# A change to a kernel

A Trainium2 kernel in raw Bass. Each change is traced through the code before it is run; then its result is given, and at the end why.

## The inputs

From the reference program:

~~~python
kernel_name = 'mk_decoder_postln_d1_seqx_r4_461b4e'
~~~

The reference program's inputs, by name, type and shape:

~~~text
x: float32 [8, 256, 256]
ctx_1024: float32 [8, 256, 256]
L0_attn_diff: float32 [4, 256, 256]
L0_attn_h_in_proj_w: float32 [1024, 256]
L0_attn_h_conv_w: float32 [512, 4]
L0_attn_h_conv_b: float32 [512]
L0_attn_h_x_proj_w: float32 [48, 512]
L0_attn_h_dt_proj_w: float32 [512, 16]
L0_attn_h_dt_proj_b: float32 [512]
L0_attn_h_A_log: float32 [512, 16]
L0_attn_h_D_param: float32 [512]
L0_attn_h_out_proj_w: float32 [256, 512]
L0_attn_d_in_proj_w: float32 [1024, 256]
L0_attn_d_conv_w: float32 [512, 4]
L0_attn_d_conv_b: float32 [512]
L0_attn_d_x_proj_w: float32 [48, 512]
L0_attn_d_dt_proj_w: float32 [512, 16]
L0_attn_d_dt_proj_b: float32 [512]
L0_attn_d_A_log: float32 [512, 16]
L0_attn_d_D_param: float32 [512]
L0_attn_d_out_proj_w: float32 [256, 512]
L0_xattn_Wq: float32 [256, 256]
L0_xattn_bq: float32 [256]
L0_xattn_Wk: float32 [256, 256]
L0_xattn_bk: float32 [256]
L0_xattn_Wv: float32 [256, 256]
L0_xattn_bv: float32 [256]
L0_xattn_Wo: float32 [256, 256]
L0_xattn_bo: float32 [256]
L0_xattn_W1: float32 [256, 1024]
L0_xattn_b1: float32 [1024]
L0_xattn_W2: float32 [1024, 256]
L0_xattn_b2: float32 [256]
L0_xattn_ln1_g: float32 [256]
L0_xattn_ln1_b: float32 [256]
L0_xattn_ln2_g: float32 [256]
L0_xattn_ln2_b: float32 [256]
L0_ffn_router_w: float32 [160, 256]
L0_ffn_expert_bias: float32 [160]
L0_ffn_w_gate: float32 [160, 128, 256]
L0_ffn_w_down: float32 [160, 256, 128]
L0_ffn_w_gate_shared: float32 [128, 256]
L0_ffn_w_down_shared: float32 [256, 128]
~~~

## The kernel

This version passes the check below. Parts that the changes do not touch are left out, as marked.

~~~python
import concourse.bass as bass
from concourse import mybir
from contextlib import ExitStack
import numpy as np
FP32 = mybir.dt.float32
BF16 = mybir.dt.bfloat16
I32 = mybir.dt.int32
U8 = mybir.dt.uint8
U32 = mybir.dt.uint32
ACT = mybir.ActivationFunctionType
ALU = mybir.AluOpType
AX = mybir.AxisListType
P = 128
NB, T, D = 8, 256, 256
NT = NB * T
KD = D // P
QT = T // P
DI = 512
NC = DI // P
NS = 16
# ... lines 21 to 23 left out
NG = 4
SG = NS // NG
NTAU = NG * NC
NDA = 2
NI = 3
NH = 4
# ... lines 30 to 63 left out
        self.sem, self.per = sem, per
    def at(self, b, c, due=False):
        v = b * self.per + c
        return (not isinstance(v, int) or v > 0) if due else v
def decoder_kernel(nc, a, out):
    ctx = ExitStack()
    with ctx:
        def sb(name, shape, dt=FP32):
            return ctx.enter_context(nc.sbuf_tensor(name, shape, dt))
        def ps(name, shape=(P, 512), dt=FP32):
            return ctx.enter_context(nc.psum_tensor(name, list(shape), dt))
        def sig(name, per=1):
            return Sig(ctx.enter_context(nc.semaphore(name)), per)
# ... lines 77 to 82 left out
        w_in = sb("w_in", [P, KD, 2 * DI])
        w_conv = sb("w_conv", [P, NC, TAPS])
        w_tap = sb("w_tap", [P, NC * TAPS, P])
        b_conv = sb("b_conv", [P, NC])
# ... lines 87 to 92 stand in the diff
        w_q = sb("w_q", [P, KD, D])
        w_k = sb("w_k", [P, KD, D])
        w_v = sb("w_v", [P, KD, D])
        w_o = sb("w_o", [P, KD, D])
# ... lines 97 to 107 left out
        ident = sb("ident", [P, P])
        earlier = sb("earlier", [P, P], BF16)
# ... lines 110 to 121 left out
        DA = [ps(f"DA{i}", (P, SG * T)) for i in range(NDA)]
        PB = ps("PB")
        Y = ps("Y")
        QA = ps("QA")
        QF = ps("QF")
# ... lines 127 to 133 stand in the diff
        k_tap = sig("k_tap")
        u_d = sig("u_d")
        gate_d = sig("gate_d")
        xdb_c = sig("xdb_c")
        bc_w = sig("bc_w", 16)
        bc_in = [sig(f"bc_in{i}", 16) for i in range(NG)]
# ... lines 140 to 142 left out
        du_d = sig("du_d")
        decay_d = sig("decay_d", NTAU)
        inflow_d = sig("inflow_d", NTAU)
        scan_d = sig("scan_d", NTAU)
# ... lines 147 to 153 stand in the diff
        out_f, r0_d = sig("out_f"), sig("r0_d")
        x1T_f, x1T_c, qT_f, qT_c = sig("x1T_f"), sig("x1T_c"), sig("qT_f"), sig("qT_c")
        sco_f, max_d, p_d = sig("sco_f"), sig("max_d"), sig("p_d")
        pT_f, pT_c = sig("pT_f"), sig("pT_c")
# ... lines 158 to 172 left out
        acc_st = sig("acc_st", 16)
# ... lines 174 to 180 left out
        a_exp, k_conv = sig("a_exp"), sig("k_conv")
        blank = sig("blank", 16)
        tick = sig("tick").sem
# ... lines 184 to 186 left out
        xin = sb("xin", [P, NC, TAPS - 1 + T])
        hT = sb("hT", [P, KF, T])
        th = sb("th", [P, NC, T])
        u = [sb(f"u{i}", [P, NC, T]) for i in range(2)]
        sz = [sb(f"sz{i}", [P, NC, T]) for i in range(2)]
        dl = [sb(f"dl{i}", [P, NC, T]) for i in range(2)]
        du = [sb(f"du{i}", [P, NC, T]) for i in range(2)]
        xdb = sb("xdb", [XP, T])
        bc_all = sb("bc_all", [P, NG, 2 * SG * T])
        bc = [bc_all[:, i, :].rearrange("p (a n t) -> p a n t", a=2, n=SG) for i in range(NG)]
        inf_all = sb("inf_all", [P, NI, SG, T])
        inf = [inf_all[:, i, :, :] for i in range(NI)]
        hb_all = sb("hb_all", [P, NH, SG, T])
        hb = [hb_all[:, i, :, :] for i in range(NH)]
# ... lines 201 to 204 left out
        kT = sb("kT", [P, KD, T])
        vv = sb("vv", [P, QT, D])
        pe_ = aT
        base2 = sb("base2", [P, QT, D])
# ... lines 209 to 215 stand in the diff
        rs = sb("rs", [P, 4, QT])
        off = sb("off", [P, 4, QT])
        nmx = sb("nmx", [P, QT])
        ssum = sb("ssum", [P, QT])
# ... lines 220 to 233 left out
        hth_l = sz[0][:, 0, :]
        st_l = sz[0][:, 1, 0:72].rearrange("p (n w) -> p n w", w=6)
        mv_l = sz[0][:, 1, 72:96].rearrange("p (n w) -> p n w", w=2)
        rs_l = sz[0][:, 1, 96:108]
        eps_l = sz[0][:, 1, 110:111]
        ad_7 = sz[0][:, 1, 112:128].bitcast(I32).rearrange("p (q k) -> p q k", q=QT)
        x2a_7, base2_7 = dl[0][:, 0:2, :], dl[0][:, 2:4, :]
        x2aT_6, x2aT_7, x2T_7 = du[0][:, 0:2, :], du[0][:, 2:4, :], du[0][:, 0:2, :]
        x2e_7 = th[:, :, :].rearrange("p c t -> p (c t)")[:, 0:QT * XW].rearrange("p (q w) -> p q w", q=QT)
        rows_of = {NB - 3: x2e[1], NB - 2: x2e[0], NB - 1: x2e_7}
# ... lines 244 to 249 stand in the diff
            return tile[:, :].rearrange("p (n t) -> p n t", n=SG)
        def exists(b):
            return not isinstance(b, int) or 0 <= b < NB
        FIRST_CROWDED = NEAR // T
# ... lines 254 to 262 left out
        L5, L6, L7 = NB - 3, NB - 2, NB - 1
# ... lines 264 to 269 left out
        lifted = sz[0][:, 2, 0:P // 2].bitcast(BF16)
# ... lines 271 to 274 left out
        def rows_half(q):
            return slice(q * P, (q + 1) * P)
        def two(ap):
            return ap.rearrange("p (c t) -> p c t", c=2)
        def front_sync(sp):
            for dst, src in ((w_in, "w_in"), (w_conv, "conv_w"), (b_conv, "conv_b"), (w_xp, "w_xp"),
                             (w_dt, "w_dt"), (b_dt, "dt_b"), (a_neg, "A_log"), (d_par, "D")):
                sp.dma_start(whole(dst), a[src]).then_inc(w_mamba.sem, 16)
            def x_load(b):
                if proj_f.at(b - 1, 6, True):
                    sp.wait_ge(proj_f.sem, proj_f.at(b - 1, 9 if b == 1 else 6))
                sp.sem_inc(tick, 1)
                sp.dma_start(xt[:, :, :], a["xT"][:, :, bass.ts(b, T)]).then_inc(xt_in.sem, 16)
            def bc_out(b):
                sp.wait_ge(xdb_c.sem, xdb_c.at(b, 1))
                sp.sem_inc(tick, 1)
                sp.dma_start(bc_dram[b].rearrange("a (n t) -> (a n) t", n=NS), xdb[2 * R:XP, :]).then_inc(bc_w.sem, 16)
            def bc_load(b, g):
                if g == 0:
                    sp.wait_ge(bc_w.sem, bc_w.at(b, 16))
                    sp.sem_inc(tick, 1)
                if outflow_d.at(b - 1, NTAU - NG + g + 1, True):
                    sp.wait_ge(outflow_d.sem, outflow_d.at(b - 1, NTAU - NG + g + 1))
                src = bc_dram[b][:, g * SG * T:(g + 1) * SG * T]
                sp.sem_inc(tick, 1)
                sp.dma_start(bc[g][:, :, :, :].rearrange("p a n t -> p a (n t)"),
                             src.unsqueeze(0).broadcast_to([P, 2, SG * T])).then_inc(bc_in[g].sem, 16)
            def q_load(b):
                if v_f.at(b - 1, 1, True):
                    sp.wait_ge(v_f.sem, v_f.at(b - 1, 1))
                sp.sem_inc(tick, 1)
                sp.dma_start(ct[:, :, :], a["cT"][:, :, bass.ts(b, T)]).then_inc(q_in.sem, 16)
            def c_load(b):
# ... lines 308 to 311 left out
                sp.sem_inc(tick, 1)
                sp.dma_start(x2a[:, :, :], a["c"][bass.ts(b, T), :].rearrange("(q p) d -> p q d", p=P)).then_inc(c_in.sem, 16)
            def residual_load(b, p):
                if res_d.at(b - 2, 1, True):
                    sp.wait_ge(res_d.sem, res_d.at(b - 2, 1))
                sp.sem_inc(tick, 1)
                sp.dma_start(x1[p][:, :, :], a["x"][bass.ts(b, T), :].rearrange("(q p) d -> p q d", p=P)).then_inc(res_in.sem, 16)
            def acc_store(b):
                sp.wait_ge(acc_d.sem, acc_d.at(b, 1))
                sp.sem_inc(tick, 1)
                sp.dma_start(acc_dram[bass.ts(b, T), :].rearrange("(q p) d -> p q d", p=P), acc[:, :, :]).then_inc(acc_st.sem, 16)
# ... lines 323 to 330 left out
            def turn(s, p):
# ... lines 332 to 343 left out
                if exists(s + 1):
                    for g in range(NG):
# ... lines 346 to 350 left out
            def last_c_load():
                sp.wait_ge(decay_d.sem, decay_d.at(L6, NTAU))
                sp.sem_inc(tick, 1)
# ... lines 354 to 358 left out
        def front_gpsimd(pool):
            g = nc.gpsimd
            g.memset(ident[:, :], 0.0).then_inc(k_pool.sem, 1)
# ... lines 362 to 375 left out
            g.affine_select(out=ident[:, :], in_=ident[:, :], compare_op=ALU.not_equal, fill=1.0, base=0,
# ... lines 377 to 379 left out
            def inflow(b, p, t):
                gr, c = t % NG, t // NG
                if t == 0:
                    pool.wait_ge(du_d.sem, du_d.at(b, 1))
                if c == 0:
                    pool.wait_ge(bc_in[gr].sem, bc_in[gr].at(b, 16))
                if scan_go.at(b, t - 1, True):
                    pool.wait_ge(scan_go.sem, scan_go.at(b, t - 1))
                    pool.sem_inc(tick, 1)
                if scan_d.at(b, t - NI + 1, True):
                    pool.wait_ge(scan_d.sem, scan_d.at(b, t - NI + 1))
                g.tensor_tensor(inf[(b * NTAU + t) % NI][:, :, :], bc[gr][:, 0, :, :],
                                du[p][:, c, :].unsqueeze(1).to_broadcast([P, SG, T]), ALU.mult).then_inc(inflow_d.sem, 1)
            def ln_root(b, i):
                pool.wait_ge(stat2[i].sem, stat2[i].at(b, 1))
                pool.sem_inc(tick, 1)
# ... lines 396 to 414 left out
                g.tensor_tensor(x2a[:, :, :], x2a[:, :, :], row(G1), ALU.mult).then_inc(aff1_d.sem, 1)
                pool.wait_ge(aff1_d.sem, aff1_d.at(b, 1))
                g.tensor_tensor(x2a[:, :, :], x2a[:, :, :], row(B1), ALU.add).then_inc(aff1_d.sem, 1)
            def base2_(b):
# ... lines 419 to 424 stand in the diff
                g.tensor_tensor(x2[p], x2[p], row(G2), ALU.mult).then_inc(aff2_d.sem, 1)
            def x1_offset(b, p):
                pool.wait_ge(x1T_f.sem, x1T_f.at(b, 1))
                pool.wait_ge(base_d.sem, base_d.at(b, 2))
                g.tensor_tensor(x1[p][:, :, :], x1[p][:, :, :], row(BB2), ALU.add)
            def scatter(b, p, c):
                if c == 0:
                    pool.wait_ge(addr_d.sem, addr_d.at(b, 1))
                    pool.sem_inc(tick, 1)
# ... lines 434 to 436 left out
            def settle(b):
                pool.wait_ge(scat.sem, scat.at(b, 16 * QT * TOPK))
                pool.sem_inc(settled.sem, 1)
            pool.sem_inc(settled.sem, 1)
# ... lines 441 to 517 left out
            def last_scatter(b, c):
                if c == 0:
                    pool.wait_ge(addr_d.sem, addr_d.at(b, 1))
                    pool.sem_inc(tick, 1)
# ... lines 522 to 558 left out
        def front_scalar(act):
            s = nc.scalar
            def x_in(b, f):
# ... lines 562 to 566 left out
                s.activation(xin[:, 2 * f:2 * f + 2, TAPS - 1:], pair(PB), ACT.Copy).then_inc(proj_c.sem, 1)
# ... lines 568 to 575 left out
            def z_in(b, p, f):
                if f == 0 and y_d.at(b - 2, NC, True):
                    act.wait_ge(y_d.sem, y_d.at(b - 2, NC))
                act.wait_ge(proj_f.sem, proj_f.at(b, f + 5))
                s.activation(sz[p][:, 2 * f:2 * f + 2, :], pair(PB), ACT.Copy).then_inc(proj_c.sem, 1)
            def gates(b, p):
# ... lines 582 to 584 left out
                s.activation(sz[p][:, :, :], sz[p][:, :, :], ACT.Silu).then_inc(gate_d.sem, 1)
                s.activation(u[p][:, :, :], du[p][:, :, :], ACT.Silu).then_inc(u_d.sem, 1)
            def x_proj(b, p):
# ... lines 588 to 592 left out
                s.activation(xdb[:, :], PB[0:XP, 0:T], ACT.Copy).then_inc(xdb_c.sem, 1)
# ... lines 594 to 602 left out
            def softplus(b, p):
# ... lines 604 to 606 left out
                s.activation(th[:, :, :], th[:, :, :], ACT.Exp, scale=-1.0).then_inc(softp.sem, 1)
# ... lines 608 to 610 left out
                act.wait_ge(u_d.sem, u_d.at(b, 1))
                s.activation(du[p][:, :, :], th[:, :, :], ACT.Ln, bias=1.0).then_inc(softp.sem, 1)
            def decay(b, p, t):
                gr, c = t % NG, t // NG
# ... lines 615 to 621 stand in the diff
                s.activation(da[:, :, 0:1], zeros[:, 0:SG].unsqueeze(2), ACT.Copy)
                for n in range(SG):
# ... lines 624 to 629 stand in the diff
            def turned_out():
                act.wait_ge(vo_f.sem, 1)
                s.activation(kT[:, :, :], pair(QA), ACT.Copy)
                s.activation(hs[:, :], QF[:, 0:D], ACT.Copy).then_inc(vo_c.sem, 1)
            def vo_out():
                act.wait_ge(vo_f.sem, 2)
                s.activation(w_v[:, :, :], pair(QA), ACT.Copy)
                s.activation(rows[:, BV, :], QF[:, 0:D], ACT.Copy).then_inc(vo_c.sem, 1)
# ... lines 638 to 642 left out
            def q_(b):
                act.wait_ge(qT_f.sem, qT_f.at(b, 1))
                if b == 0:
                    act.wait_ge(w_rest.sem, 16 * 21)
                    s.activation(ws_d[:, :], ws_d[:, :], ACT.Copy, scale=0.5)
                    s.activation(b_q[:, :], b_q[:, :], ACT.Copy, scale=-SCALE).then_inc(k_tap.sem, 1)
                    act.wait_ge(k_tap.sem, 2)
                for i in range(KD):
                    ins = s.activation(qT[:, i, :], pair(QA)[:, i, :], ACT.Identity, bias=b_q[:, i:i + 1], scale=-SCALE)
                ins.then_inc(qT_c.sem, 1)
            def softmax(b):
                act.wait_ge(max_d.sem, max_d.at(b, 1))
                for i in range(QT):
                    ins = s.activation(pe_[:, i, :], pair(QA)[:, i, :], ACT.Exp, bias=nmx[:, i:i + 1], scale=-1.0,
                                       accum_out=ssum[:, i:i + 1])
                ins.then_inc(p_d.sem, 1)
            def normalise(b, i, src):
                act.wait_ge(root_d[i].sem, root_d[i].at(b, 4))
                for q in range(QT):
                    ins = s.activation(src[:, q, :], src[:, q, :], ACT.Identity, bias=off[:, i, q:q + 1], scale=rs[:, i, q:q + 1])
# ... lines 663 to 669 left out
            def shared(b):
                act.wait_ge(sh_f.sem, sh_f.at(b, 1))
                act.wait_ge(ranked.sem, ranked.at(b, 1))
                s.activation(hth, QA[:, 0:T], ACT.Tanh, scale=0.5).then_inc(sh_c.sem, 1)
            def chosen_exp(b):
                act.wait_ge(pick.sem, pick.at(b, 2))
                s.activation(pr[:, :, :], top[:, :, :], ACT.Exp, scale=-1.0).then_inc(lg_e.sem, 1)
# ... lines 677 to 682 left out
                s.dma_start(rows_, zeros[:, :].bitcast(I32).unsqueeze(1).to_broadcast([P, NOVER, XW])).then_inc(blank.sem, 16)
            act.wait_ge(w_mamba.sem, 16 * 8)
            act.wait_ge(k_pool.sem, 16)
            s.activation(a_neg[:, :, :], a_neg[:, :, :], ACT.Exp).then_inc(a_exp.sem, 1)
# ... lines 687 to 692 stand in the diff
                for f in range(2):
                    act.wait_ge(proj_f.sem, f + 1)
                    s.activation(xin[:, 2 * f:2 * f + 2, TAPS - 1:], pair(FB[f]), ACT.Copy).then_inc(proj_c.sem, 1)
                for f in range(2):
# ... lines 697 to 705 left out
                s.activation(xdb[:, :], PB[0:XP, 0:T], ACT.Copy).then_inc(xdb_c.sem, 1)
# ... lines 707 to 714 left out
                for f in range(2):
                    act.wait_ge(proj_f.sem, f + 8)
                    s.activation(sz[0][:, 2 * f:2 * f + 2, :], pair(FB[1 - f]), ACT.Copy).then_inc(proj_c.sem, 1)
                decay(0, 0, 0)
                decay(0, 0, 1)
                act.wait_ge(proj_c.sem, 8)
                s.activation(sz[0][:, :, :], sz[0][:, :, :], ACT.Silu).then_inc(gate_d.sem, 1)
            first_batch()
# ... lines 723 to 728 stand in the diff
                if exists(s) and s > 0:
                    decay(s, p, 3)
                if exists(s + 1) and s >= 0:
                    z_in(s + 1, 1 - p, 0)
                if exists(s):
                    decay(s, p, 4)
                if 0 <= s < 3:
                    clear_near(s)
                if exists(s):
                    decay(s, p, 5)
                if exists(s - 2):
                    copy_out(s - 2, x2aT_f, QF, fT, x2aT_c)
                if exists(s - 3):
                    chosen_exp(s - 3)
                if exists(s + 1) and s >= 0:
                    z_in(s + 1, 1 - p, 1)
                    gates(s + 1, 1 - p)
# ... lines 746 to 751 stand in the diff
                if exists(s - 2):
                    ffn1(s - 2, 1)
                if exists(s):
                    decay(s, p, 7)
# ... lines 756 to 768 left out
                    dt_proj(s + 1, 1 - p, 0)
                if exists(s - 1):
                    q_(s - 1)
                if exists(s - 2):
# ... lines 773 to 778 stand in the diff
                    decay(s, p, 10)
                if exists(s + 1) and s >= 0:
                    dt_proj(s + 1, 1 - p, 1)
                    softplus(s + 1, 1 - p)
# ... lines 783 to 787 left out
                    softplus_ln(s + 1, 1 - p)
                if exists(s - 1):
                    copy_out(s - 1, pT_f, QA, qT, pT_c)
                if exists(s):
# ... lines 792 to 797 stand in the diff
                    x_in(s + 2, 0)
                if s == -1:
                    decay(0, 0, 2)
                if exists(s):
# ... lines 802 to 822 left out
            def last_eps():
                s.activation(eps_l, zeros[:, 0:1], ACT.Copy, bias=LN_EPS).then_inc(k_tap.sem, 1)
                s.activation(lifted, ident[:, :], ACT.Copy, scale=float(LIFT)).then_inc(k_tap.sem, 1)
# ... lines 826 to 841 left out
            def last_shared(b):
                act.wait_ge(sh_f.sem, sh_f.at(b, 1))
                act.wait_ge(hs_d.sem, hs_d.at(b - 1, 1))
                s.activation(hth_l, Y[:, 0:T], ACT.Tanh, scale=0.5).then_inc(sh_c.sem, 1)
            def x2aT6_out():
                act.wait_ge(x2aT_f.sem, x2aT_f.at(L6, 1))
                s.activation(x2aT_6, two(QA), ACT.Copy).then_inc(x2aT_c.sem, 1)
# ... lines 849 to 854 left out
            def x2T6_out():
                act.wait_ge(x2T_f.sem, x2T_f.at(L6, 1))
                act.wait_ge(sh_f.sem, sh_f.at(L5, 1))
                s.activation(fT[:, :, :], two(QA), ACT.Copy).then_inc(x2T_c.sem, 1)
            def x1T7_out(q):
                act.wait_ge(x1T_f.sem, x1T_f.at(L7, q + 1))
                s.activation(aT[:, :, rows_half(q)], two(A7[q][:, 0:D]), ACT.Copy).then_inc(x1T_c.sem, 1)
            def q7_out(i):
                act.wait_ge(qT_f.sem, qT_f.at(L7, i + 1))
                s.activation(qT[:, i, :], A7[i][:, 0:T], ACT.Identity, bias=b_q[:, i:i + 1], scale=-SCALE).then_inc(qT_c.sem, 1)
            def softmax7(q):
                act.wait_ge(max_d.sem, max_d.at(L7, q + 1))
                s.activation(pe_[:, q, :], A7[q][:, 0:T], ACT.Exp, bias=nmx[:, q:q + 1], scale=-1.0,
                             accum_out=ssum[:, q:q + 1]).then_inc(p_d.sem, 1)
            def pT7_out(q):
                act.wait_ge(pT_f.sem, pT_f.at(L7, q + 1))
                s.activation(qT[:, :, rows_half(q)], two(A7[q][:, 0:T]), ACT.Copy).then_inc(pT_c.sem, 1)
            def x2aT7_out(q):
                act.wait_ge(x2aT_f.sem, x2aT_f.at(L7, q + 1))
                s.activation(x2aT_7[:, :, rows_half(q)], two(A7[q][:, 0:D]), ACT.Copy).then_inc(x2aT_c.sem, 1)
# ... lines 875 to 878 left out
                    c = 2 * f + i
                    ins = s.activation(hT[:, c, :], two(DA1[f % 2])[:, i, :], ACT.Relu, bias=b_1[:, c:c + 1])
                ins.then_inc(h_c.sem, 1)
            def x2T7_out(q):
# ... lines 883 to 888 stand in the diff
                root0(0)
                root0(1)
                last_shared(L5)
                x1T7_out(0)
# ... lines 893 to 928 left out
        def front_tensor(pe):
# ... lines 930 to 953 left out
            def x_proj(b, p):
                pe.wait_ge(u_d.sem, u_d.at(b, 1))
                pe.wait_ge(proj_c.sem, proj_c.at(b, 6))
                for c in range(NC):
                    ins = mm(PB[0:XP, 0:T], w_xp[:, c, :], u[p][:, c, :], start=c == 0, stop=c == NC - 1)
                ins.then_inc(proj_f.sem, 1)
            def dt_proj(b, f):
                if f == 0:
                    pe.wait_ge(xdb_c.sem, xdb_c.at(b, 1))
                else:
                    pe.wait_ge(proj_c.sem, proj_c.at(b, 7))
                for i in range(2):
# ... lines 966 to 981 stand in the diff
                    pe.wait_ge(acc_d.sem, acc_d.at(b - 2, 1))
                elif mg_c.at(b - 1, 1, True):
                    pe.wait_ge(mg_c.sem, mg_c.at(b - 1, 1))
                for q in range(QT):
                    for c in range(NC):
                        ins = mm(pair(QA)[:, q, :], u[p][:, c, q * P:(q + 1) * P], w_out[:, c, :], start=c == 0, stop=c == NC - 1)
                ins.then_inc(out_f.sem, 1)
            def turned(src, bank, filled):
                for q in range(QT):
                    for k in range(KD):
                        ins = tr(pair(bank)[:, k, q * P:(q + 1) * P], src[:, q, k * P:(k + 1) * P], ident[:, :])
# ... lines 993 to 1019 left out
            def vo_turned():
                pe.wait_ge(w_rest.sem, 16 * 21)
                for k in range(KD):
                    for c in range(KD):
                        tr(pair(QA)[:, k, c * P:(c + 1) * P], w_v[:, c, k * P:(k + 1) * P], ident[:, :])
                for k in range(KD):
                    ins = tr(QF[:, k * P:(k + 1) * P], rows[:, BV, k * P:(k + 1) * P], ident[:, :])
                ins.then_inc(vo_f.sem, 1)
            def vo():
# ... lines 1029 to 1032 left out
                for k in range(KD):
                    mm(QF[:, 0:D], hs[:, k * P:(k + 1) * P], w_o[:, k, :], start=k == 0, stop=False)
                mm(QF[:, 0:D], ident[:, :], rows[:, BO, :], start=False, stop=True).then_inc(vo_f.sem, 1)
# ... lines 1036 to 1095 left out
            def shared_out(b):
                pe.wait_ge(hs_d.sem, hs_d.at(b, 1))
                for q in range(QT):
                    ins = mm(pair(QA)[:, q, :], hs[:, q * P:(q + 1) * P], ws_d[:, :], start=True, stop=True)
                ins.then_inc(so_f.sem, 1)
            def rank(b):
                pe.wait_ge(mask_d.sem, mask_d.at(b, 1))
                pe.wait_ge(lg_c.sem, lg_c.at(b, 1))
                pe.wait_ge(msum_d.sem, msum_d.at(b, 1))
                mm(QF[:, 0:NE], earlier[:, :], msk_b[:, 0, :], start=True, stop=False)
                mm(QF[:, 0:NE], ones[:, :], m_sum[:, :], start=False, stop=True)
                mm(QF[:, NE:2 * NE], earlier[:, :], msk_b[:, 1, :], start=True, stop=False)
                mm(QF[:, NE:2 * NE], ones[:, :], msk_b[:, 0, :], start=False, stop=False)
                mm(QF[:, NE:2 * NE], ones[:, :], m_sum[:, :], start=False, stop=True).then_inc(cum_f.sem, 1)
            def crowded_rank(b):
# ... lines 1111 to 1121 left out
                mm(homed[:, 0:NE], ident[:, :], home[:, :], start=True, stop=False)
# ... lines 1123 to 1134 left out
                for q in range(QT):
                    at = slice(q * NE, (q + 1) * NE)
                    if q > 0:
                        mm(homed[:, at], ident[:, :], home[:, :], start=True, stop=False)
# ... lines 1139 to 1144 left out
            def first_batch():
# ... lines 1146 to 1166 left out
                for c in range(NC):
                    ins = mm(PB[0:XP, 0:T], w_xp[:, c, :], u[0][:, c, :], start=c == 0, stop=c == NC - 1)
# ... lines 1169 to 1177 left out
                    projected(FB[1 - f], f + 2)
            first_batch()
            def turn(s, p):
                if exists(s - 1):
# ... lines 1182 to 1203 stand in the diff
                    sum_(s, 2)
                if exists(s - 2):
                    ffn1(s - 2, 0)
                if exists(s):
                    sum_(s, 3)
                if exists(s + 1) and s >= 0:
                    x_proj(s + 1, 1 - p)
# ... lines 1211 to 1217 stand in the diff
                    ffn1(s - 2, 2)
                if exists(s + 1) and s >= 0:
                    dt_proj(s + 1, 0)
                if exists(s - 1):
# ... lines 1222 to 1227 stand in the diff
                    sum_(s, 5)
                    sum_(s, 6)
                if s == 0:
                    vo()
                if exists(s - 1):
                    scores(s - 1)
                if exists(s + 1) and s >= 0:
                    dt_proj(s + 1, 1)
                if exists(s - 2):
                    ffn2(s - 2, range(0, 3))
                if exists(s):
                    sum_(s, 7)
                if exists(s - 2):
                    ffn2(s - 2, range(3, 6))
                if exists(s):
# ... lines 1243 to 1253 stand in the diff
                if exists(s):
                    v_(s)
                    sum_(s, 9)
                    sum_(s, 10)
                if exists(s + 2) and s > -2:
                    in_proj(s + 2, 0)
                if exists(s):
                    sum_(s, 11)
# ... lines 1262 to 1267 stand in the diff
                if exists(s + 2) and s > -2:
                    conv_(s + 2, 0)
                if exists(s - 2) and s < L7:
                    shared(s - 2)
                if exists(s):
                    sum_(s, 13)
                if exists(s - 2):
                    router(s - 2)
            def out7(c):
                if c == 0:
                    pe.wait_ge(outflow_d.sem, outflow_d.at(L7, NTAU - 1))
                pe.wait_ge(y_d.sem, y_d.at(L7, c + 1))
                for q in range(QT):
                    ins = mm(A7[q][:, 0:D], u[1][:, c, rows_half(q)], w_out[:, c, :], start=c == 0, stop=c == NC - 1, skip_group_check=True)
                    if c == NC - 1:
                        ins.then_inc(out_f.sem, 1)
            def turned7(q, src, filled):
                for k in range(KD):
                    ins = tr(A7[q][:, k * P:(k + 1) * P], src[:, q, k * P:(k + 1) * P], ident[:, :])
# ... lines 1287 to 1295 left out
            def scores7(q):
                pe.wait_ge(qT_c.sem, qT_c.at(L7, KD))
                for k in range(KD):
                    ins = mm(A7[q][:, 0:T], qT[:, k, rows_half(q)], kT[:, k, :], start=k == 0, stop=k == KD - 1)
# ... lines 1300 to 1303 left out
            def merge7(q):
                pe.wait_ge(pT_c.sem, pT_c.at(L7, q + 1))
                for k in range(KD):
                    ins = mm(A7[q][:, 0:D], qT[:, k, rows_half(q)], vv[:, k, :], start=k == 0, stop=k == KD - 1)
# ... lines 1308 to 1322 left out
            def ffn2_7(q):
                pe.wait_ge(h_c.sem, h_c.at(L7, 4))
                for k in range(KF):
                    ins = mm(A7[q][:, 0:D], hT[:, k, rows_half(q)], w_2[:, k, :], start=k == 0, stop=k == KF - 1)
# ... lines 1327 to 1330 left out
            def last_router(b, q):
# ... lines 1332 to 1337 left out
                mm(QF[:, at], ident[:, :], b_r[:, :], start=True, stop=False)
# ... lines 1339 to 1343 left out
                for k in range(KD):
                    ins = mm(QF[:, at], x2T_[:, k, rows_half(q)], w_r[:, k, :], start=False, stop=k == KD - 1)
                if q == QT - 1:
                    ins.then_inc(lg_c.sem, 1)
            def x2aT6():
                pe.wait_ge(aff1_d.sem, aff1_d.at(L6, 2))
                pe.wait_ge(mg_c.sem, mg_c.at(L6, 1))
                for q in range(QT):
                    for k in range(KD):
                        ins = tr(two(QA)[:, k, rows_half(q)], x2a[:, q, k * P:(k + 1) * P], ident[:, :])
# ... lines 1354 to 1365 left out
            def ffn2_6(q):
                pe.wait_ge(h_c.sem, h_c.at(L6, 4))
                for k in range(KF):
                    ins = mm(two(PB)[:, q, :], hT[:, k, rows_half(q)], w_2[:, k, :], start=k == 0, stop=k == KF - 1)
                if q == QT - 1:
                    ins.then_inc(ff_f.sem, 1)
            def x2T6():
                pe.wait_ge(stat1[2].sem, stat1[2].at(L6, step23(L6, 1, 9)))
                for q in range(QT):
                    for k in range(KD):
                        ins = tr(two(QA)[:, k, rows_half(q)], x2[0][:, q, k * P:(k + 1) * P], ident[:, :])
                ins.then_inc(x2T_f.sem, 1)
            def last_shared(b, src):
                if b == L5:
                    pe.wait_ge(y_d.sem, y_d.at(L7, NC))
# ... lines 1381 to 1384 left out
                for k in range(KD):
                    ins = mm(Y[:, 0:T], ws_g[:, k, :], src[:, k, :], start=k == 0, stop=k == KD - 1)
                ins.then_inc(sh_f.sem, 1)
            def last_shared_out(b):
                pe.wait_ge(hs_d.sem, hs_d.at(b, 1))
                for q in range(QT):
                    ins = mm(pair(Y)[:, q, :], hs[:, q * P:(q + 1) * P], ws_d[:, :], start=True, stop=True)
                ins.then_inc(so_f.sem, 1)
            def tail():
                sum_(L7, 14)
                x2aT6()
                out7(0)
# ... lines 1397 to 1402 stand in the diff
                last_shared(L5, fT)
                x1T7(0)
                crowded_rank(L5)
                x1T7(1)
# ... lines 1407 to 1441 left out
        def front_vector(dve):
# ... lines 1443 to 1445 left out
            v.tensor_copy(home[:, :], iota_i[0]).then_inc(k_conv.sem, 1)
            v.tensor_copy(slot0[:, :], iota_i[1]).then_inc(k_conv.sem, 1)
            v.tensor_copy(pairs[:, :], pairs_i).then_inc(k_conv.sem, 1)
            dve.wait_ge(k_conv.sem, 3)
# ... lines 1450 to 1456 stand in the diff
            def softplus_max(b, p):
                v.scalar_tensor_tensor(dl[p][:, :, :], dl[p][:, :, :], 0.0, du[p][:, :, :], ALU.max, ALU.add).then_inc(lost.sem, 1)
            def delta(b, p):
                dve.wait_ge(lost.sem, lost.at(b, 2))
# ... lines 1461 to 1464 left out
            def scan(b, t):
                dve.wait_ge(decay_d.sem, decay_d.at(b, t + 1))
                dve.wait_ge(inflow_d.sem, inflow_d.at(b, t + 1))
                dve.sem_inc(scan_go.sem, 1)
# ... lines 1469 to 1471 left out
            def outflow(b, t):
                if sum_d.at(b, t - NH + 1, True):
                    dve.wait_ge(sum_d.sem, sum_d.at(b, t - NH + 1))
                dve.wait_ge(scan_d.sem, scan_d.at(b, t + 1))
                v.tensor_tensor(hb[t % NH][:, :, :], states(DA[t % NDA]), bc[t % NG][:, 1, :, :],
# ... lines 1477 to 1487 stand in the diff
                    dve.wait_ge(vo_c.sem, 2)
                v.tensor_tensor(vv[:, :, :], pair(PB), rows[:, BV, :].unsqueeze(1).to_broadcast([P, QT, D]), ALU.add).then_inc(v_c.sem, 1)
            def moments(i, src, b):
                for q in range(QT):
                    v.bn_stats(stats[:, i, q, :], src[:, q, :]).then_inc(stat1[i].sem, 1)
                dve.wait_ge(stat1[i].sem, stat1[i].at(b, QT))
                dve.sem_inc(tick, 1)
# ... lines 1495 to 1517 left out
            def ln2(b, p):
# ... lines 1519 to 1522 left out
                v.tensor_tensor(x2[p], pair(QF), base2[:, :, :], ALU.add).then_inc(ff_c.sem, 1)
# ... lines 1524 to 1534 left out
            def shared(b):
                dve.wait_ge(sh_c.sem, sh_c.at(b, 1))
                v.scalar_tensor_tensor(hs[:, :], hth, 1.0, QA[:, 0:T], ALU.add, ALU.mult).then_inc(hs_d.sem, 1)
            def shared_out(b, p):
                dve.wait_ge(so_f.sem, so_f.at(b, 1))
                if acc_st.at(b - 1, 16, True):
                    dve.wait_ge(acc_st.sem, acc_st.at(b - 1, 16))
                dve.wait_ge(norm_d[3].sem, norm_d[3].at(b, 1))
                v.tensor_tensor(acc[:, :, :], pair(QA), x2[p], ALU.add).then_inc(acc_d.sem, 1)
            def choose(b, lg):
                dve.wait_ge(lg_c.sem, lg_c.at(b, 1))
                dve.sem_inc(tick, 1)
                for q in range(QT):
                    v.max(top[:, q, :], lg[:, q, :]).then_inc(pick.sem, 1)
                for q in range(QT):
                    dve.wait_ge(pick.sem, pick.at(b, q + 1))
                    dve.sem_inc(tick, 1)
# ... lines 1552 to 1578 left out
            def address(b):
# ... lines 1580 to 1583 left out
                dve.sem_inc(ranked.sem, 1)
# ... lines 1585 to 1632 left out
            def turn(s, p):
# ... lines 1634 to 1690 left out
                    ln2(s - 2, p)
                if exists(s):
                    scan(s, 12)
                    v_(s)
# ... lines 1695 to 1706 stand in the diff
                    outflow(s, 14)
                    scan(s, 15)
                    outflow(s, 15)
            def ln0_last():
# ... lines 1711 to 1759 left out
            def ln23_last(b, qs):
# ... lines 1761 to 1763 left out
                if b == L6:
# ... lines 1765 to 1767 left out
                    for q in qs:
                        v.tensor_tensor(x2_[:, q, :], two(PB)[:, q, :], base2[:, q, :], ALU.add).then_inc(st.sem, 1)
# ... lines 1770 to 1805 left out
            def last_shared(b):
                dve.wait_ge(sh_c.sem, sh_c.at(b, 1))
                v.scalar_tensor_tensor(hs[:, :], hth_l, 1.0, Y[:, 0:T], ALU.add, ALU.mult).then_inc(hs_d.sem, 1)
            def last_shared_out(b):
                dve.wait_ge(so_f.sem, so_f.at(b, 1))
                dve.wait_ge(acc_st.sem, acc_st.at(b - 1, 16))
                if b == L5:
                    dve.wait_ge(norm_d[3].sem, norm_d[3].at(b, 1))
                v.tensor_tensor(acc[:, :, :], pair(Y), rows_of[b][:, :, 0:D], ALU.add).then_inc(acc_d.sem, 1)
# ... lines 1815 to 1856 left out
        sz_flat = [t[:, :, :].rearrange("p c t -> p (c t)") for t in sz]
# ... lines 1858 to 1871 left out
        few = iter(range(BASE + 2 * NBLK, NG * 2 * SG * T, 16))
# ... lines 1873 to 1891 left out
        both = sz_flat[0][:, 7 * P + 64:7 * P + 80].rearrange("p (s a) -> p s a", a=2)
# ... lines 1893 to 1955 left out
        def experts_gpsimd(pool):
            g = nc.gpsimd
            last = last_filled(pool)
            def scatter(i, s_, half):
                pool.wait_ge(pid_d.sem, pid_d.at(i, s_ // PAIR + 1))
                pool.wait_ge(dn_c.sem, dn_c.at(i, s_ + 1))
                pool.sem_inc(tick, 1)
# ... lines 1963 to 1969 left out
        def experts_tensor(pe):
            mm = nc.tensor.matmul
            last = last_filled(pe)
            def turned(i, s_):
# ... lines 1974 to 1976 left out
                for k in range(KD):
                    ins = nc.tensor.transpose(XT[s_ % 2][:, k * P:(k + 1) * P], xg[s_][:, k * P:(k + 1) * P], ident[:, :])
# ... lines 1979 to 2005 left out
        def experts_scalar(act):
# ... lines 2007 to 2013 left out
            def weighted(i, s_):
# ... lines 2015 to 2018 left out
                s.activation(ys[s_][:, :], DN[s_ % 2][:, 0:D], ACT.Identity, scale=both[:, s_, 0:1]).then_inc(dn_c.sem, 1)
# ... lines 2020 to 2138 left out
        S = [PB, QA, QF]
        def combine_sync(sp, last):
            sp.wait_ge(acc_st.sem, acc_st.at(NB - 1, 16))
            for s_ in range(UNROLL):
                sp.wait_ge(y_sc[s_].sem, y_sc[s_].at(last, 16))
                sp.sem_inc(tick, 1)
# ... lines 2145 to 2159 left out
        def combine_tensor(pe):
            for t in range(NTILE):
# ... lines 2162 to 2167 left out
                for k in range(TOPK // 2):
                    nc.tensor.matmul(bank[:, 0:D], ident[:, :], Y8[i][:, k * D:(k + 1) * D], start=k == 0, stop=False)
                nc.tensor.matmul(bank[:, 0:D], ident[:, :], ac[i][:, :], start=False, stop=True).then_inc(sum_f.sem, 1)
# ... lines 2171 to 2265 left out
~~~

## The check

Each version is built for the chip and then run in the instruction-level simulator with its race detector on. The run must end, and the outputs must be finite and agree with the reference within bounds. A version can fail by a data race, a semaphore race, a deadlock, NaN or inf, wrong values, a read of memory that it has not written, or a refusal by the build. The simulator fills memory that was never written with NaN and refuses most reads of bytes that still belong to an earlier tile.

## Change 1, to the kernel above

~~~diff
--- before.py
+++ after.py
@@ -87,6 +87,7 @@
         w_xp = sb("w_xp", [P, NC, XP])
         w_dt = sb("w_dt", [R, DI])
         b_dt = sb("b_dt", [P, NC])
+        d_tap = sb("d_tap", [P, NC, P])
         a_neg = sb("a_neg", [P, NC, NS])
         d_par = sb("d_par", [P, NC])
         w_out = sb("w_out", [P, NC, D])
@@ -127,7 +128,6 @@
         w_mamba = sig("w_mamba")
         w_rest = sig("w_rest")
         k_pool = sig("k_pool")
-        k_scaled = sig("k_scaled")
         xt_in = sig("xt_in", 16)
         proj_f = sig("proj_f", 9)
         proj_c = sig("proj_c", 8)
@@ -147,7 +147,7 @@
         scan_go = sig("scan_go", NTAU)
         outflow_d = sig("outflow_d", NTAU)
         sum_d = sig("sum_d", NTAU)
-        y_du = sig("y_du", NC)
+        yt_c, yb_f = sig("yt_c", NC), sig("yb_f", NC)
         y_d = sig("y_d", NC)
         q_in, c_in, res_in = sig("q_in", 16), sig("c_in", 16), sig("res_in", 16)
         v_f, v_c, kT_f, kT_c = sig("v_f"), sig("v_c"), sig("kT_f"), sig("kT_c")
@@ -209,7 +209,8 @@
         x2a = sb("x2a", [P, QT, D])
         x2 = [x2e[i][:, :, 0:D] for i in range(2)]
         hs = sb("hs", [P, T])
-        acc = sb("acc", [P, QT, D])
+        yt = hs
+        acc = base2
         stats = sb("stats", [P, 4, QT, 6])
         mv = sb("mv", [P, 4, QT, 2])
         ve = sb("ve", [P, 4, QT])
@@ -244,6 +245,7 @@
         ad_of = {NB - 3: ad_i[1], NB - 2: ad_i[0], NB - 1: ad_7}
         fresh, grown = xt[:, 0, 0:NE], xt[:, 1, 0:NE]
         full, used = xin[:, 0, 0:NE], xin[:, 1, 0:1]
+        YT = Y[:, 0:T]
         def pair(bank):
             return bank[:, :].rearrange("p (c t) -> p c t", c=2)
         def states(tile):
@@ -419,6 +421,9 @@
                 pool.wait_ge(aff1_d.sem, aff1_d.at(b, 2))
                 if ff_c.at(b - 1, 1, True):
                     pool.wait_ge(ff_c.sem, ff_c.at(b - 1, 1))
+                if b < L6 and acc_st.at(b - 1, 16, True):
+                    pool.wait_ge(acc_st.sem, acc_st.at(b - 1, 16))
+                pool.sem_inc(tick, 1)
                 g.tensor_tensor(base2[:, :, :], x2a[:, :, :], row(B2), ALU.add).then_inc(aff1_d.sem, 1)
             def ln2_affine(b, p):
                 pool.wait_ge(norm_d[2].sem, norm_d[2].at(b, 1))
@@ -615,7 +620,7 @@
                 if t == 0:
                     act.wait_ge(dl_d.sem, dl_d.at(b, 1))
                     if isinstance(b, int) and b == 0:
-                        act.wait_ge(k_scaled.sem, 2)
+                        act.wait_ge(k_conv.sem, 4)
                 if outflow_d.at(b, t - NDA + 1, True):
                     act.wait_ge(outflow_d.sem, outflow_d.at(b, t - NDA + 1))
                 da = states(DA[t % NDA])
@@ -624,6 +629,11 @@
                     st = gr * SG + n
                     ins = s.activation(da[:, n, 1:T], dl[p][:, c, 1:T], ACT.Exp, scale=a_neg[:, c, st:st + 1])
                 ins.then_inc(decay_d.sem, 1)
+            def yt_out(b, c):
+                act.wait_ge(sum_d.sem, sum_d.at(b, NG * (c + 1)))
+                if yb_f.at(b, c, True):
+                    act.wait_ge(yb_f.sem, yb_f.at(b, c))
+                s.activation(yt[:, :], YT, ACT.Copy).then_inc(yt_c.sem, 1)
             def copy_out(b, filled, bank, dst, done):
                 act.wait_ge(filled.sem, filled.at(b, 1))
                 s.activation(dst[:, :, :], pair(bank), ACT.Copy).then_inc(done.sem, 1)
@@ -687,6 +697,8 @@
             for c in range(NC):
                 for k in range(TAPS):
                     ins = s.activation(w_tap[:, c * TAPS + k, :], ident[:, :], ACT.Copy, scale=w_conv[:, c, k:k + 1])
+            for c in range(NC):
+                ins = s.activation(d_tap[:, c, :], ident[:, :], ACT.Copy, scale=d_par[:, c:c + 1])
             ins.then_inc(k_tap.sem, 1)
             def first_batch():
                 FB = [PB, QA]
@@ -723,6 +735,7 @@
             def turn(s, p):
                 if exists(s) and s > 0:
                     decay(s, p, 1)
+                    yt_out(s - 1, 3)
                     decay(s, p, 2)
                 if exists(s + 1) and s >= 0:
                     conv_out(s + 1, 1 - p, 1)
@@ -746,6 +759,7 @@
                 if exists(s - 2):
                     ffn1(s - 2, 0)
                 if exists(s):
+                    yt_out(s, 0)
                     decay(s, p, 6)
                 if exists(s + 1) and s >= 0:
                     x_proj(s + 1, 1 - p)
@@ -773,6 +787,7 @@
                     ffn1(s - 2, 3)
                 if exists(s):
                     decay(s, p, 9)
+                    yt_out(s, 1)
                 if s == 0:
                     vo_out()
                 if exists(s):
@@ -792,6 +807,7 @@
                     k_(s)
                     decay(s, p, 12)
                     decay(s, p, 13)
+                    yt_out(s, 2)
                 if exists(s - 2):
                     normalise(s - 2, 2, x2[p])
                 if exists(s + 2) and s > -2:
@@ -883,6 +899,7 @@
                 act.wait_ge(x2T_f.sem, x2T_f.at(L7, q + 1))
                 s.activation(x2T_7[:, :, rows_half(q)], two(A7[q][:, 0:D]), ACT.Copy).then_inc(x2T_c.sem, 1)
             def tail():
+                yt_out(L7, 3)
                 chosen_exp(L5)
                 last_eps()
                 ffn1_6(0)
@@ -966,16 +983,25 @@
                     c = 2 * f + i
                     ins = mm(pair(PB)[:, i, :], w_dt[:, c * P:(c + 1) * P], xdb[0:R, :], start=True, stop=True)
                 ins.then_inc(proj_f.sem, 1)
+            def skip_(b, p, c):
+                if y_d.at(b, c, True):
+                    pe.wait_ge(y_d.sem, y_d.at(b, c))
+                for q in range(QT):
+                    mm(YT[:, rows_half(q)], u[p][:, c, rows_half(q)], d_tap[:, c, :], start=q == 0, stop=False, skip_group_check=True)
             def sum_(b, t):
                 gr, c = t % NG, t // NG
-                if gr == 0:
-                    if y_d.at(b, c, True):
-                        pe.wait_ge(y_d.sem, y_d.at(b, c))
                 pe.wait_ge(outflow_d.sem, outflow_d.at(b, t + 1))
                 for n in range(SG):
-                    ins = mm(Y[:, 0:T], ident[:, :], hb[t % NH][:, n, :],
-                             start=gr == 0 and n == 0, stop=gr == NG - 1 and n == SG - 1, skip_group_check=True)
+                    for q in range(QT):
+                        ins = mm(YT[:, rows_half(q)], hb[t % NH][:, n, rows_half(q)], ident[:, :], is_transpose=True,
+                                 start=False, stop=gr == NG - 1 and n == SG - 1, skip_group_check=True)
                 ins.then_inc(sum_d.sem, 1)
+            def turned_back(b, c):
+                pe.wait_ge(yt_c.sem, yt_c.at(b, c + 1))
+                for q in range(QT):
+                    ins = mm(YT[:, rows_half(q)], yt[:, rows_half(q)], ident[:, :], is_transpose=True,
+                             start=q == 0, stop=True, skip_group_check=True)
+                ins.then_inc(yb_f.sem, 1)
             def out_proj(b, p):
                 pe.wait_ge(y_d.sem, y_d.at(b, NC))
                 if acc_d.at(b - 2, 1, True):
@@ -1182,22 +1208,24 @@
                     sum_(s - 1, 14)
                 if exists(s - 3):
                     shared_out(s - 3)
+                if exists(s - 1):
+                    sum_(s - 1, 15)
                 if exists(s + 1) and s >= 0:
                     conv_(s + 1, 1)
                 if exists(s - 1):
-                    sum_(s - 1, 15)
+                    turned_back(s - 1, 3)
                 if exists(s + 1) and s >= 0:
                     in_proj(s + 1, 2)
                 if exists(s - 3):
                     rank(s - 3)
                 if exists(s):
+                    skip_(s, p, 0)
                     sum_(s, 0)
+                    sum_(s, 1)
                 if exists(s - 1):
                     out_proj(s - 1, 1 - p)
                 if exists(s + 1) and s >= 0:
                     in_proj(s + 1, 3)
-                if exists(s):
-                    sum_(s, 1)
                 if exists(s - 2):
                     x2aT(s - 2)
                 if exists(s):
@@ -1211,7 +1239,7 @@
                 if exists(s - 2):
                     ffn1(s - 2, 1)
                 if exists(s):
-                    sum_(s, 4)
+                    turned_back(s, 0)
                 if s == 0:
                     vo_turned()
                 if exists(s - 2):
@@ -1222,6 +1250,9 @@
                     x1T(s - 1, 1 - p)
                 if exists(s - 2):
                     ffn1(s - 2, 3)
+                if exists(s):
+                    skip_(s, p, 1)
+                    sum_(s, 4)
                 if exists(s - 1):
                     q_(s - 1)
                 if exists(s):
@@ -1243,11 +1274,14 @@
                     k_(s)
                 if exists(s - 2):
                     ffn2(s - 2, range(6, 10))
+                if exists(s):
+                    turned_back(s, 1)
                 if exists(s - 1):
                     pT(s - 1)
                 if exists(s - 2):
                     ffn2(s - 2, range(10, 16))
                 if exists(s):
+                    skip_(s, p, 2)
                     sum_(s, 8)
                 if exists(s - 1):
                     merge(s - 1)
@@ -1262,6 +1296,8 @@
                 if exists(s + 2) and s > -2:
                     in_proj(s + 2, 1)
                 if exists(s):
+                    turned_back(s, 2)
+                    skip_(s, p, 3)
                     sum_(s, 12)
                 if exists(s - 2):
                     x2T(s - 2, p)
@@ -1397,6 +1433,7 @@
                 sum_(L7, 15)
                 out7(1)
                 ffn1_6(0)
+                turned_back(L7, 3)
                 out7(2)
                 out7(3)
                 ffn1_6(1)
@@ -1450,7 +1487,7 @@
             dve.sem_inc(ranked.sem, 1)
             dve.sem_inc(msum_d.sem, 1)
             dve.wait_ge(a_exp.sem, 1)
-            v.tensor_scalar(a_neg[:, :, :], a_neg[:, :, :], -1.0, None, ALU.mult).then_inc(k_scaled.sem, 2)
+            v.tensor_scalar(a_neg[:, :, :], a_neg[:, :, :], -1.0, None, ALU.mult).then_inc(k_conv.sem, 1)
             def softplus(b, p):
                 dve.wait_ge(softp.sem, softp.at(b, 4))
                 v.scalar_tensor_tensor(th[:, :, :], xin[:, :, TAPS - 1:], -1.0, th[:, :, :], ALU.add, ALU.subtract).then_inc(lost.sem, 1)
@@ -1477,11 +1514,8 @@
                                 ALU.mult).then_inc(outflow_d.sem, 1)
             def y(b, p, c):
                 dve.wait_ge(gate_d.sem, gate_d.at(b, 1))
-                dve.wait_ge(sum_d.sem, sum_d.at(b, NG * (c + 1)))
-                v.scalar_tensor_tensor(Y[:, 0:T], u[p][:, c, :], d_par[:, c:c + 1], Y[:, 0:T],
-                                       ALU.mult, ALU.add).then_inc(y_du.sem, 1)
-                dve.wait_ge(y_du.sem, y_du.at(b, c + 1))
-                v.tensor_tensor(u[p][:, c, :], Y[:, 0:T], sz[p][:, c, :], ALU.mult).then_inc(y_d.sem, 1)
+                dve.wait_ge(yb_f.sem, yb_f.at(b, c + 1))
+                v.tensor_tensor(u[p][:, c, :], YT, sz[p][:, c, :], ALU.mult).then_inc(y_d.sem, 1)
             def v_(b):
                 dve.wait_ge(v_f.sem, v_f.at(b, 1))
                 if isinstance(b, int) and b == 0:
@@ -1695,12 +1729,13 @@
                     outflow(s, 12)
                 if exists(s + 1):
                     delta_u(s + 1, 1 - p)
+                if exists(s):
+                    y(s, p, 2)
                 if exists(s - 2):
                     ln3(s - 2, p)
                 if exists(s - 1):
                     ln1(s - 1)
                 if exists(s):
-                    y(s, p, 2)
                     scan(s, 13)
                     outflow(s, 13)
                     scan(s, 14)
~~~

### Trace

1. The hunks in order.
- `d_tap [P, NC, P]` FP32 is added: 4·128·4 = 2048 B per partition.
- `k_scaled` goes. `y_du` becomes `yt_c`, `yb_f`, both `NC` per batch.
- `acc` loses its own 2048 B and aliases `base2`; `yt` aliases `hs`; `YT = Y[:, 0:T]`.
- Pool `base2_` gains a wait on `acc_st` for `b < L6`.
- `decay(0,…,0)` waits `k_conv` 4.
- Scalar gains `yt_out`, the `d_tap` fills and the calls for c = 0..3.
- Tensor gains `skip_` and `turned_back`; `sum_` becomes accumulating transposes; several sums move.
- Vector scales `a_neg` under `k_conv`; `y` becomes one multiply; `y(s, p, 2)` moves before `ln3`.

2. Space and semaphores. `d_tap` adds 2048 B, and the removed `acc` [P, 2, 256] FP32 gives back 2·256·4 = 2048 B: net zero. Two semaphores leave and two arrive.

3. Is `d_tap` written before its first read? Scalar waits `w_mamba` 16·8, whose eight loads include `(d_par, "D")`, and `k_pool` 16 for `ident`. The `k_tap` increment now sits on the last `d_tap` copy. Scalar's queue is strict FIFO, so `k_tap` 1 covers `w_tap` as well as `d_tap`. Tensor's own `k_tap` wait is in omitted lines, but the conv needs `w_tap` under the same count and comes before `skip_(0, 0, 0)`. `q_` still sees 2 only after its own second increment.

4. `k_conv`: three conversions reach 3, Vector waits 3, then the scale takes it to 4. Could an earlier increment meet the value 4? The only printed increments are those three and the scale, all on Vector. The count agrees with `wait_ge(k_conv.sem, 3)`.

5. Arithmetic of the new sum. `skip_` gives `u[:, c, half].T @ diag(D)`: partition = time, column = channel. With `start=q == 0`, q=0 clears the bits of bank Y on all four quadrants, and q=1 finds them clear and overwrites, setting them. Each `hb` half, transposed against `ident`, lands at the same [time, channel]. Over 4 groups of 4 states that is 16 additions per half. `turned_back` transposes `yt[:, half]` to [channel, time half], q=0 clearing and q=1 overwriting. Then `y` multiplies by `sz`. This equals (sum + D·u)·silu(z).

6. Does a transpose with `start=False` add? The Trainium skill's PSUM page says a transpose of 1- or 2-byte elements never accumulates. `hb`, `yt` and `ident` are all default FP32, and the same page says an fp32 transpose sets its bits and confines "never adds" to the narrow ones. The 4-byte form therefore adds. The input and output dtypes match. The page does not show the simulator's own treatment, so a small risk stays.

7. Bank Y accesses, c = 0, batch s: `skip_` waits `y_d(s, 0)`, so all Vector reads of batch s-1 are done. Sums 0..3 follow in order. `yt_out` waits `sum_d` 4 and reads. `turned_back` waits `yt_c` 1 before writing. `y` waits `yb_f` 1. `skip_` c=1 waits `y_d` 1. Each change of engine has a semaphore. In the tail, `last_shared(L5)` waits `y_d(L7, NC)`.

8. Is `u[p][:, c, :]` stable for `skip_`? `y` overwrites it only after `yb_f(c+1)`, which follows `skip_(c)` on Tensor. Its first write is covered by `u_d`, waited in `x_proj`. Closed.

9. `hs` as `yt`. In turn s Tensor runs `shared_out(s-3)`, which reads `hs`, and then `sum_(s-1, 15)`. `yt_out(s-1, 3)` waits for that sum, so the write follows the read. `turned_back(s-1, 3)` and those for c = 0, 1, 2 of batch s read it next. `shared(s-2)` on Tensor comes after `turned_back(s, 2)`, and Vector writes `hs` only through `sh_f` → `sh_c`. Turn 0: `vo_turned` follows `turned_back(0, 0)`, `turned_out` waits `vo_f` 1, `vo` reads before `sum_(0, 7)`, and `yt_out(0, 1)` waits `sum_d` 8. In the tail `turned_back(L7, 3)` precedes `last_shared(L5)`. No overlap.

10. `acc` as `base2`. Vector `shared_out(b-1)` writes it in turn b+2 and a DMA reads it. `base2_(b)` waits `acc_st(b-1)`: b=0 gives 0 and no wait, b=1 gives 16, b=5 gives 80. `ln2(b)` reads it in turn b+2, Vector then waits for that read's `ff_c`, and `shared_out(b)` writes in turn b+3. For b=6 there is no wait, but Pool has already passed 80 at b=5, so the store of `acc(4)` is complete. Then `last_shared_out(L5)` writes `acc` while `ln23_last(L6)` must have read `base2`. That Vector order stands in lines left out, so it stays open.

11. Can the `acc_st` wait hang Pool? The call site of `base2_` and the place of `acc_store` in Sync's turn are left out. The store of `s-3` waits for Vector's `shared_out(s-3)` in turn s, and `base2_(s-2)` is consumed by `ln2(s-2)` before `scan(s, 12)`, which leaves a window. Nothing printed closes a cycle.

12. Scheduling of the new waits, middle turn.
- c=0: `yt_out(s, 0)` needs `sum_3`. Before it Tensor needs x2aT output, already issued by Scalar. `turned_back(s, 0)` sits behind `x_proj(s+1)` and `ffn1(1)`, whose Scalar producers `gates` and `ffn1(0)` precede `yt_out`.
- c=1: before `sum_7` Tensor needs `qT_c`, `proj_c` 7 and `h_c`, all issued on Scalar before `decay(9)`. `decay(9)` needs outflow 7, which needs sum 3 only.
- c=2: `yt_out` follows `decay(13)`, which needs outflow 11. Sum 11 sits behind `v_` and `in_proj(s+2, 0)`, whose `PB` release is Vector's `v_`, before the moved `y`.

13. Does the moved `y(s, p, 2)` block? It now needs `turned_back(s, 2)`, behind `in_proj(s+2, 1)`, which needs Scalar `x_in(s+2, 0)`, behind `normalise(s-2, 2)`. That normalise depends on `ln2(s-2)`, already issued on Vector. `ln3`, before `scan(s, 13)` in both versions, appears to need the same normalise, though its body is left out. Pool's inflow 14 needs `scan_go` for scan 12, already given. `delta(s+1)` also precedes it, so `xin` can be released. No cycle.

14. c=3 across turns: Scalar does `decay(s, 1)`, then `yt_out(s-1, 3)`. Tensor reaches `turned_back(s-1, 3)` after `conv_(s+1, 1)`. `z_in(s+1)` needs `y_d(s-1, 4)` and comes after `yt_out` on Scalar. `skip_(s, p, 0)` and sums 0 and 1 now precede `out_proj(s-1)`; sum 1 needs `decay(s, 1)`, issued earlier. In the tail, `yt_out(L7, 3)` needs sum 15, behind `x2aT6` and `out7(0)`, neither of which needs a later Scalar line that is printed.

15. Weighing. No certain fault is found. The riskiest new access is Pool's write of `base2` over bytes a store may still read, closed by `pool.wait_ge(acc_st.sem, acc_st.at(b - 1, 16))`. What stays open is the unseen Vector order in the tail (wrong values or a race) and the place of `base2_` in Pool's turn (a deadlock). The forecast is a pass with moderate confidence.

Verdict before the run: it passes the check (chance of passing: 70 in 100).

### Result

The version passed the check. It also gave the right result on a Trainium2 chip.

## Why change 1 passed

A near version failed with a data race:

~~~text
PsumBankConflict: PSUM bank conflict (core 0): Activation READ(Y) and the earlier PE WRITE(Y) both use PSUM bank 5, partitions 0-31, and nothing orders them: the earlier instruction is PE instruction #108 and engine Activation is only synchronized with PE instructions through #106.
Prior Instruction I-9977 :  PE Matmult out=[dt.float32@Y_set+384:[[512, 128], [1, 128]]] in=[dt.float32@d_tap_set+128:[[512, 128], [1, 128]], dt.float32@u0_set+384:[[1024, 128], [1, 128]]] start_tensor_calc=False stop_tensor_calc=False tile_size=(128, 128) tile_position=(0, 0) 
[cut]
~~~

From that version to this one (the hunks that bear on the fault; 10 others are left out):

~~~diff
--- before.py
+++ after.py
@@ -246,6 +246,5 @@
         fresh, grown = xt[:, 0, 0:NE], xt[:, 1, 0:NE]
         full, used = xin[:, 0, 0:NE], xin[:, 1, 0:1]
-        def y_half(c):
-            return Y[:, c % 2 * T:(c % 2 + 1) * T]
+        YT = Y[:, 0:T]
         def pair(bank):
             return bank[:, :].rearrange("p (c t) -> p c t", c=2)
@@ -635,5 +634,5 @@
                 if yb_f.at(b, c, True):
                     act.wait_ge(yb_f.sem, yb_f.at(b, c))
-                s.activation(yt[:, :], y_half(c), ACT.Copy).then_inc(yt_c.sem, 1)
+                s.activation(yt[:, :], YT, ACT.Copy).then_inc(yt_c.sem, 1)
             def copy_out(b, filled, bank, dst, done):
                 act.wait_ge(filled.sem, filled.at(b, 1))
@@ -986,8 +985,8 @@
                 ins.then_inc(proj_f.sem, 1)
             def skip_(b, p, c):
-                if y_d.at(b, c - 1, True):
-                    pe.wait_ge(y_d.sem, y_d.at(b, c - 1))
-                for q in range(QT):
-                    mm(y_half(c)[:, rows_half(q)], u[p][:, c, rows_half(q)], d_tap[:, c, :], start=q == 0, stop=False, skip_group_check=True)
+                if y_d.at(b, c, True):
+                    pe.wait_ge(y_d.sem, y_d.at(b, c))
+                for q in range(QT):
+                    mm(YT[:, rows_half(q)], u[p][:, c, rows_half(q)], d_tap[:, c, :], start=q == 0, stop=False, skip_group_check=True)
             def sum_(b, t):
                 gr, c = t % NG, t // NG
@@ -1001,6 +1000,6 @@
                 pe.wait_ge(yt_c.sem, yt_c.at(b, c + 1))
                 for q in range(QT):
-                    ins = mm(y_half(c)[:, rows_half(q)], yt[:, rows_half(q)], ident[:, :], is_transpose=True,
-                             start=b == L7 and c == NC - 1 and q == 0, stop=True, skip_group_check=True)
+                    ins = mm(YT[:, rows_half(q)], yt[:, rows_half(q)], ident[:, :], is_transpose=True,
+                             start=q == 0, stop=True, skip_group_check=True)
                 ins.then_inc(yb_f.sem, 1)
             def out_proj(b, p):
@@ -1238,5 +1235,4 @@
                 if exists(s):
                     sum_(s, 3)
-                    skip_(s, p, 1)
                 if exists(s + 1) and s >= 0:
                     x_proj(s + 1, 1 - p)
@@ -1256,4 +1251,7 @@
                 if exists(s - 2):
                     ffn1(s - 2, 3)
+                if exists(s):
+                    skip_(s, p, 1)
+                    sum_(s, 4)
                 if exists(s - 1):
                     q_(s - 1)
~~~

All of this traffic uses one PSUM bank, `Y`, shared by three engines. Tensor sums into it, Scalar copies it out in `yt_out`, Tensor writes the turned result back, and Vector reads it in `y`. The deciding rule, from the PSUM skill page and the message, is that two engines must be ordered per bank and quadrant, not per column.

The near version alternated halves with `y_half(c)`. It issued `skip_(s, p, 1)` right after `sum_(s, 3)`, waiting only for `y_d.at(b, c - 1)`. For b = 0, c = 1 that value is 0, so no wait was issued. The message fits: `Y_set+384`, `d_tap_set+128` and `u0_set+384` are c = 1, q = 1 of `skip_`. The Activation read is likely `yt_out(0, 0)` on the first half, in disjoint columns but the same bank 5.

Here `skip_` waits for `y_d.at(b, c)`. That count comes after Vector's read, which waits for `yb_f`, which follows `turned_back`, which waits for `yt_c`, the end of Scalar's copy. The chain closes before the next channel group opens the bank.

Because the bank is then drained, `start=q == 0` in `skip_` and `turned_back` can clear its bits without harming an open sum. `skip_(s, p, 1)` was also moved, and in this version `skip_` for c = 1, 2 and 3 stands after `turned_back` for c - 1, so program order does not deadlock on the longer wait.

The trace in hindsight. The forecast was right. Step 7 decided it: it follows `sum_d`, `yt_c`, `yb_f` and `y_d` round bank `Y` and finds a semaphore at each change of engine, including `skip_` c=1 waiting for `y_d` 1. The result settles step 6's doubt about fp32 transposes with `start=False`, in the simulator and on the chip. Steps 10 and 11 rested on left-out lines: the order of Vector in the tail, and the places of `base2_` and `acc_store`. The pass shows no fault reported there. Step 13 relied on the left-out body of `ln3`, and steps 12 and 14 on left-out waits for the projections. Step 15 named the `base2` write as riskiest, whereas the near version failed in `Y`.

To carry over. When a PSUM accumulator is handed between Tensor, Scalar and Vector, check that the first matmul of the next group is ordered with every other engine's access to that bank and quadrant, even where the two groups use different columns.
